# A change to a kernel

A Trainium2 kernel in raw Bass. Each change is traced through the code before it is run; then its result is given, and at the end why.

## The inputs

The reference program's inputs, by name, type and shape:

~~~text
L0_attn_in_features: float32 [2, 2048, 256]
L0_attn_q_proj_weight: float32 [256, 256]
L0_attn_k_proj_weight: float32 [256, 256]
L0_attn_v_proj_weight: float32 [256, 256]
L0_attn_o_proj_weight: float32 [256, 256]
L0_ffn_router_DE: float32 [256, 8]
L0_ffn_w_in_shared_FD: float32 [512, 256]
L0_ffn_w_out_shared_DF: float32 [256, 512]
L0_ffn_w_swiglu_FD: float32 [512, 256]
L0_ffn_w_in_eDF: float32 [8, 256, 512]
L0_ffn_w_swiglu_eDF: float32 [8, 256, 512]
L0_ffn_w_out_eFD: float32 [8, 512, 256]
L1_attn_W: float32 [512, 256]
L1_ffn_W1: float32 [1024, 256]
L1_ffn_b1: float32 [1024]
L1_ffn_W2: float32 [256, 1024]
L1_ffn_b2: float32 [256]
~~~

## The kernel

This version passes the check below. Parts that the changes do not touch are left out, as marked.

~~~python
from contextlib import ExitStack, contextmanager
import concourse.bass as bass
from concourse import mybir
F32 = mybir.dt.float32
F32R = mybir.dt.float32r
BF16 = mybir.dt.bfloat16
I32 = mybir.dt.int32
ALU = mybir.AluOpType
ACT = mybir.ActivationFunctionType
AX = mybir.AxisListType
P = 128
BATCH, SEQ, D = 2, 2048, 256
TOK = BATCH * SEQ
DC = D // P
TILES = TOK // P
TB = 4
BT = TB * P
BLOCKS = TOK // BT
HEADS, DH = 16, D // 16
HG = 4
GROUPS = HEADS // HG
# ... lines 22 to 27 left out
EXPERTS, TOP_K, FF = 8, 2, 512
FC = FF // P
D_FF = 4 * D
# ... lines 31 to 37 stand in the diff
    return handle
def sems(k, stem, names):
    return [sem(k, f"{stem}_{n}") for n in names.split()]
# ... lines 41 to 47 left out
            def _(pool):
                for handle in k["used"]:
                    pool.sem_clear(handle)
# ... lines 51 to 53 left out
def hold(eng, k, sem, value):
    eng.wait_ge(sem, value)
    eng.sem_inc(k["passed"], 1)
def is_first(i):
    return isinstance(i, int) and i == 0
def is_last(i, count):
    return isinstance(i, int) and i == count - 1
def at_least(value):
    return max(value, 0) if isinstance(value, int) else value
def over_blocks(eng, count, body):
    for j in range(2):
        body(j, j, 0)
    if count > 4:
        with eng.Fori(1, count // 2 - 1) as n:
            for j in range(2):
                body(2 * n + j, j, n)
    for j in range(2):
        body(count - 2 + j, j, count // 2 - 1)
# ... lines 72 to 97 left out
def phase_constants(k):
    nc = k["nc"]
    made, picked = sems(k, "constants", "made picked")
    with nc.Block() as block:
        @block.gpsimd
        def _(pool):
# ... lines 104 to 109 left out
            pool.affine_select(out=k["causal"][:, :], in_=k["causal"][:, :], compare_op=ALU.is_ge, fill=-3.0e38,
                               base=0, pattern=[[-1, P]], channel_multiplier=1).then_inc(picked, 1)
            pool.affine_select(out=k["ident"][:, :], in_=k["ident"][:, :], compare_op=ALU.not_equal, fill=1.0,
                               base=0, pattern=[[-1, P]], channel_multiplier=1).then_inc(picked, 1)
            pool.affine_select(out=k["head_sel"][:, :], in_=k["head_sel"][:, :], compare_op=ALU.is_ge, fill=0.0,
                               base=0, pattern=[[-DH, P // DH]], channel_multiplier=1).then_inc(picked, 1)
            pool.wait_ge(picked, 3)
            pool.affine_select(out=k["head_sel"][:, :], in_=k["head_sel"][:, :], compare_op=ALU.is_ge, fill=0.0,
                               base=DH - 1, pattern=[[DH, P // DH]], channel_multiplier=-1).then_inc(picked, 1)
# ... lines 119 to 140 left out
        last = dve.tensor_scalar(out(t), w["X"][:, bass.ds(first + TB * b + t, 1), :], w["moments"][:, j, t, 0:1],
                                 w["rstd"][:, j, t:t + 1], ALU.subtract, ALU.mult)
    last.then_inc(w["xn_ok"], 1)
def phase_qkv(k):
    nc, io = k["nc"], k["io"]
    with ExitStack() as mem:
        def sb(name, shape, dt):
            return mem.enter_context(nc.sbuf_tensor(name, shape, dt))
        def ps(name, shape, dt=F32):
            return mem.enter_context(nc.psum_tensor(name, shape, dt))
# ... lines 151 to 153 left out
        xn = sb("xn1", [P, 2, TB, D], F32)
# ... lines 155 to 164 left out
        over = sb("over", [1, 2, 8], F32)
        zeros = sb("shift_zeros", [P, HEADS * TOK * 3 // P], BF16)
# ... lines 167 to 208 left out
            def _(pool):
                pool.memset(zeros[:, :].bitcast(I32), 0).then_inc(zero_ok, 1)
                pool.wait_ge(zero_ok, 1)
                pool.memset(k["first_stacks"][1][SHIFT_ROWS:P], 1.0).then_inc(zero_ok, 1)
                pool.wait_ge(zero_ok, 2)
                def body(i, j, n):
                    pool.wait_ge(part2_ok, i + 1)
                    wait_past(pool, parts_out[j], 48 * n)
                    pool.tensor_tensor(part3[:, j], rest[:, j], part2[:, j], ALU.subtract).then_inc(part3_ok, 1)
                over_blocks(pool, BLOCKS, body)
# ... lines 219 to 352 left out
    for slots, dst, m in ((Q_SLOTS, Q, 0), (K_SLOTS, K, 1)):
# ... lines 354 to 356 left out
def phase_shift(k):
    nc, io = k["nc"], k["io"]
    QT = SEQ // P
    with ExitStack() as mem:
        def sb(name, shape, dt):
            return mem.enter_context(nc.sbuf_tensor(name, shape, dt))
# ... lines 363 to 378 left out
            def _(sp):
                with where_unsafe(sp):
                    load_stacks(sp, io, 0, 0, Q[:, :, :], K[:, :, :], loaded)
                    with sp.Fori(0, GROUPS - 1) as g:
                        for b in range(BATCH):
                            hold(sp, k, scores_ok, EACH * (BATCH * g + b + 1))
                            load_stacks(sp, io, g + b, 1 - b, Q[:, :, :], K[:, :, :], loaded)
                    sp.wait_ge(scores_ok, EACH * (UNITS - 1))
                    load_stacks(sp, io, GROUPS - 1, 1, Q[:, :, :], K[:, :, :], loaded)
                    sp.wait_ge(loaded, 16 * 12 * UNITS)
# ... lines 389 to 449 left out
def phase_attention(k):
    nc, io = k["nc"], k["io"]
# ... lines 452 to 459 left out
    with ExitStack() as mem:
        def sb(name, shape, dt):
            return mem.enter_context(nc.sbuf_tensor(name, shape, dt))
# ... lines 463 to 472 left out
        ones_ok, zero_ok, v_ok, scores_ok, exp_ok, mask_ok, pv_ok, sums_ok, turned_ok, inv_ok, result_ok = sems(
            k, "attention", "ones_ok zero_ok v_ok scores_ok exp_ok mask_ok pv_ok sums_ok turned_ok inv_ok result_ok")
# ... lines 475 to 478 left out
            def load(eng, u, g, j):
                load_stacks(eng, io, g, j, Q[j], K[j], loaded[j])
                load_shifts(eng, u, j)
# ... lines 482 to 485 left out
                def store(u, j, n):
                    for q in range(SLICES):
                        hold(sp, k, result_ok, SLICES * u + q + 1 + 2)
                        to = io["attended"].rearrange("g b (s t p) c -> (g b) s p t c", p=P, t=TB)
                        sp.dma_start(to[bass.ds(u, 1), q].rearrange("o p t c -> p (o t) c"),
                                     result[:, q % 2].rearrange("p t h d -> p t (h d)")).then_inc(stored[q % 2], 16)
# ... lines 492 to 502 left out
            def _(pool):
                pool.memset(K[1][SHIFT_ROWS:P], 1.0).then_inc(ones_ok, 1)
                pool.wait_ge(ones_ok, 1)
                with pool.Fori(0, UNITS // 2) as n:
                    for j in range(2):
                        u = 2 * n + j
                        for g in DIAG:
                            off = TILE_LIST[g][2]
                            block_of = probs[:, g % PROB_BUFS, :, off:off + P]
                            hold(pool, k, exp_ok, 2 * NT * u + 2 * g + 2 + 2)
                            pool.affine_select(out=block_of, in_=block_of, compare_op=ALU.is_ge, fill=0.0, base=0,
                                               pattern=[[0, HG], [1, P]], channel_multiplier=-1).then_inc(mask_ok, 1)
            @block.scalar
            def _(act):
                act.sem_inc(exp_ok, 2)
                with act.Fori(0, UNITS // 2) as n:
                    for j in range(2):
                        u = 2 * n + j
                        for g, (q, t, off) in enumerate(TILE_LIST):
                            for p in range(2):
                                s = 2 * g + p
                                if p == 0:
                                    act.wait_ge(pv_ok, NT * u + g + 1)
                                act.wait_ge(scores_ok, 2 * NT * u + s + 1)
                                act.activation(probs[:, g % PROB_BUFS, 2 * p:2 * p + 2, off:BT],
                                               ps_s[:, s % SCORE_BUFS, :, off:BT], ACT.Exp).then_inc(exp_ok, 1)
# ... lines 529 to 620 left out
def phase_tokens(k):
    nc, io = k["nc"], k["io"]
    FULL = [P, TB, EXPERTS, EXPERTS]
    RANKS, PLACES, CHOSEN = 12, 6, 7
    with ExitStack() as mem:
        def sb(name, shape, dt):
            return mem.enter_context(nc.sbuf_tensor(name, shape, dt))
        def ps(name, shape, dt=F32):
            return mem.enter_context(nc.psum_tensor(name, shape, dt))
# ... lines 630 to 633 left out
        rows = sb("attended_rows", [P, 2, TB, GROUPS, HG * DH], F32)
        aT_hi, aT_lo = sb("aT_hi", [P, DC, BT], F32R), sb("aT_lo", [P, DC, BT], F32R)
        xn = sb("xn2", [P, 2, TB, D], F32)
# ... lines 637 to 645 left out
        before = sb("before", [P, P], BF16)
        ones = sb("ones_square", [P, P], BF16)
        region_int = sb("region_int", [P, EXPERTS], I32)
        region = sb("region", [P, EXPERTS], F32)
        base = sb("next_row", [P, EXPERTS], F32)
        place = sb("place", [P, TB, EXPERTS], F32)
        picked = sb("picked", [P, TOP_K, TB, EXPERTS], F32)
# ... lines 653 to 665 stand in the diff
        tile_row = sb("tile_row_f", [1, SLOT_TILES], F32)
        end_row = sb("end_row", [1, EXPERTS], I32)
        wi_hi, wi_lo = sb("w_in_hi", [P, DC, FF], F32R), sb("w_in_lo", [P, DC, FF], F32R)
        wg_hi, wg_lo = sb("w_swiglu_hi", [P, DC, FF], F32R), sb("w_swiglu_lo", [P, DC, FF], F32R)
        wo_hi, wo_lo = sb("w_out_hi", [P, FC, D], F32R), sb("w_out_lo", [P, FC, D], F32R)
# ... lines 671 to 684 stand in the diff
        ps_b = ps("ps_places", [P, TB + 1, EXPERTS])
        norm = layer_norm(k, mem, "ln2")
# ... lines 687 to 694 stand in the diff
        mid_ok, gated_ok, silu_ok, h_ok, hi_ok, lo_ok, s_ok, s_used = sems(
            k, "shared", "mid_ok gated_ok silu_ok h_ok hi_ok lo_ok s_ok s_used")
        with nc.Block() as block:
            @block.sync
            def _(sp):
                def load(i):
                    b, t0 = i * BT // SEQ, i * BT % SEQ
                    for g in range(GROUPS):
                        sp.dma_start(rows[:, i % 2, :, g, :],
                                     io["attended"][g, b, t0:t0 + BT, :].rearrange("(t p) c -> p t c", p=P)
                                     ).then_inc(rows_in[i % 2], 16)
                sp.dma_start(w_raw[:, :, :], io["wo"].rearrange("(c p) n -> p c n", p=P)).then_inc(w_in, 16)
                load(0)
                sp.dma_start(r_raw[:, :, :], io["router"].rearrange("(c p) n -> p c n", p=P)).then_inc(w_in, 16)
# ... lines 709 to 721 stand in the diff
                                             ).then_inc(k["experts_in"], 16)
                sp.wait_ge(pad_ok, 1)
                for e in range(EXPERTS):
                    at = sp.value_load(end_row[0:1, e:e + 1], min_val=e * REGION, max_val=e * REGION + TOK)
                    sp.dma_start(io["slots_in"][bass.ds(at, P), :], zeros[:, :]).then_inc(pads_out, 16)
                sp.wait_ge(spare_ok, 16)
                sp.wait_ge(pads_out, 16 * EXPERTS)
            @block.gpsimd
            def _(pool):
                pool.memset(zeros[:, :], 0.0).then_inc(made, 1)
                pool.memset(lower[:, :, :], 1.0).then_inc(made, 1)
                pool.memset(higher[:, :, :], 1.0).then_inc(made, 1)
                pool.memset(before[:, :], 1.0).then_inc(made, 1)
                pool.memset(ones[:, :], 1.0).then_inc(made, 1)
# ... lines 736 to 742 stand in the diff
                                   pattern=[[-1, EXPERTS], [1, EXPERTS]], channel_multiplier=0).then_inc(made, 1)
                pool.affine_select(out=before[:, :], in_=before[:, :], compare_op=ALU.is_gt, fill=0.0, base=0,
                                   pattern=[[1, P]], channel_multiplier=-1).then_inc(made, 1)
                def low(b, f):
                    pool.wait_ge(hi_ok, FC * b + f + 1)
                    pool.tensor_tensor(h_lo[:, f], h[:, f % 2], h_hi[:, f].bitcast(F32), ALU.subtract
                                       ).then_inc(lo_ok, 1)
                def scatter(b, s):
                    r, t = s % TOP_K, s // TOP_K
                    pool.wait_ge(scaled_ok, TOP_K * TB * b + s + 1)
                    pool.indirect_dma_start(
                        out=io["slots_in"],
                        out_offset=bass.IndirectOffsetOnAxis(ap=k["slot"][:, r, TB * b + t:TB * b + t + 1], axis=0),
                        in_=scaled[:, s, :], in_offset=None).then_inc(scattered, 16)
                for b in range(BLOCKS + 1):
                    left = list(range(TOP_K * TB)) if b else []
                    if b:
                        pool.wait_ge(place_step, PLACES * b)
# ... lines 761 to 767 left out
                pool.wait_ge(scattered, 16 * TOP_K * TILES)
            @block.scalar
            def _(act):
                def gates(b):
                    act.wait_ge(rank_step, RANKS * b + RANKS)
                    wait_past(act, scaled_ok, at_least(TOP_K * TB * b))
                    act.activation(gate[:, :, :], score_of[:, :, :], ACT.Sigmoid).then_inc(gate_ok, 1)
# ... lines 775 to 798 left out
            def _(dve):
# ... lines 800 to 806 left out
                def rank_block(b):
                    local = 0
                    def link(op):
                        nonlocal local
                        local += 1
                        op.then_inc(rank_step, 1)
                        dve.wait_ge(rank_step, RANKS * b + local)
# ... lines 814 to 829 left out
                def chosen_scores(b):
                    local = CHOSEN
                    def link(op):
                        nonlocal local
                        local += 1
                        op.then_inc(rank_step, 1)
                        dve.wait_ge(rank_step, RANKS * b + local)
# ... lines 837 to 840 left out
                    wait_past(dve, gate_ok, b)
                    link(dve.tensor_reduce(score_of[:, :, :], picked[:, :, :, :], AX.X, ALU.add))
                    assert local == RANKS
                def place_block(b):
                    local = 0
                    def link(op):
                        nonlocal local
                        local += 1
                        op.then_inc(place_step, 1)
                        dve.wait_ge(place_step, PLACES * b + local)
                    dve.wait_ge(counted, b + 1)
                    link(dve.tensor_tensor(place[:, :, :], ps_b[:, 0:TB, :],
                                           base[:, :].unsqueeze(1).to_broadcast([P, TB, EXPERTS]), ALU.add))
                    link(dve.tensor_tensor(base[:, :], base[:, :], ps_b[:, TB, :], ALU.add))
                    for r in range(TOP_K):
                        link(dve.tensor_tensor(picked[:, r], is_rank[:, r], place[:, :, :], ALU.mult))
                    link(dve.tensor_reduce(place_of[:, :, :], picked[:, :, :, :], AX.X, ALU.add))
                    link(dve.tensor_copy(k["slot"][:, :, bass.ds(TB * b, TB)], place_of[:, :, :]))
                    assert local == PLACES
# ... lines 860 to 868 stand in the diff
                    nonlocal table
                    table += 1
                    op.then_inc(table_step, 1)
                    dve.wait_ge(table_step, table)
                def make_tables():
                    dve.tensor_copy(end_row[:, :], base[0:1, :]).then_inc(pad_ok, 1)
                    link(dve.tensor_tensor(count[:, :], base[:, :], region[:, :], ALU.subtract))
                    link(dve.tensor_scalar(padded[:, :], count[:, :], float(P - 1), None, ALU.add))
# ... lines 877 to 892 stand in the diff
                    link(dve.tensor_tensor(passed_end[:, :, :], tile_start[:, :].unsqueeze(2).to_broadcast(table_shape),
                                           ends[0:1, :].unsqueeze(1).to_broadcast(table_shape), ALU.is_ge))
                    link(dve.tensor_reduce(expert[:, :], passed_end[:, :, :], AX.X, ALU.add))
                    link(dve.tensor_scalar(k["tile_expert"][:, :], expert[:, :], float(EXPERTS - 1), None, ALU.min))
                    link(dve.tensor_tensor(skipped[:, :, :], passed_end[:, :, :],
                                           unused[0:1, :].unsqueeze(1).to_broadcast(table_shape), ALU.mult))
                    link(dve.tensor_reduce(tile_row[:, :], skipped[:, :, :], AX.X, ALU.add))
                    link(dve.tensor_tensor(tile_row[:, :], tile_row[:, :], tile_start[:, :], ALU.add))
                    link(dve.tensor_scalar(k["tile_place"][:, :], tile_row[:, :], 1.0 / P, None, ALU.mult))
                def step(i, j, n):
# ... lines 903 to 919 left out
                    if live(i - 1):
                        for f in range(FC):
# ... lines 922 to 925 left out
                            dve.tensor_tensor(h[:, f % 2], silu[:, f % 2], ps_g[:, :], ALU.mult).then_inc(h_ok, 1)
# ... lines 927 to 933 left out
                    if isinstance(i, int) and i == 0:
                        for n, (raw, hi, lo) in enumerate(zip(s_raws, (wi_hi, wg_hi, wo_hi), (wi_lo, wg_lo, wo_lo))):
                            dve.wait_ge(s_high, n + 1)
                            dve.tensor_tensor(lo[:, :, :], raw, hi[:, :, :].bitcast(F32), ALU.subtract
                                              ).then_inc(s_split, 1)
                dve.sem_inc(s_used, 2)
                dve.wait_ge(w_in, 32)
# ... lines 941 to 947 stand in the diff
                over_steps(dve, step)
            @block.tensor
            def _(pe):
                def turn_a(i, j, n):
                    pe.wait_ge(rows_in[j], 16 * GROUPS * (n + 1))
                    wait_past(pe, x_turn["lo_ok"], at_least(DC * (i - 1)))
                    turn_block(pe, a_turn, i, lambda t, c: rows[:, j, t, 2 * c:2 * c + 2, :].rearrange("p g c -> p (g c)"))
# ... lines 955 to 970 left out
                def scores(i, j):
                    pe.wait_ge(x_turn["lo_ok"], DC * i + DC)
                    wait_past(pe, rank_step, at_least(RANKS * (i - 1) + 2))
# ... lines 974 to 1010 left out
                def step(i, j, n):
# ... lines 1012 to 1019 left out
                    if live(i - 1):
                        scores(i - 1, 1 - j)
                        if isinstance(i, int) and i == 1:
                            pe.wait_ge(s_split, 3)
# ... lines 1024 to 1029 left out
def phase_experts(k):
    nc, io = k["nc"], k["io"]
    with ExitStack() as mem:
        def sb(name, shape, dt):
            return mem.enter_context(nc.sbuf_tensor(name, shape, dt))
        def ps(name, shape, dt=F32):
            return mem.enter_context(nc.psum_tensor(name, shape, dt))
# ... lines 1037 to 1043 stand in the diff
        hT = sb("slot_hT", [P, FC, P], F32)
        y = sb("slot_y", [P, 2, D], F32)
        ps_x, ps_h, ps_y = ps("ps_xT", [P, DC, P]), ps("ps_hT", [P, FC, P]), ps("ps_slot_y", [P, D])
        ps_m, ps_g = ps("ps_slot_mid", [P, 2, FF]), ps("ps_slot_gated", [P, 2, FF])
        w_in = sem(k, "experts_w_in")
# ... lines 1049 to 1055 stand in the diff
                if (n % 3 == 2) == own:
                    eng.wait_ge(w_high, n + 1)
                    eng.tensor_tensor(lo, lo.bitcast(F32), hi.bitcast(F32), ALU.subtract).then_inc(w_low, 1)
        with nc.Block() as block:
            @block.sync
            def _(sp):
                src = io["slots_in"].rearrange("(s p) d -> s p d", p=P)
                def load(i, j):
                    at = sp.value_load(k["tile_place"][0:1, bass.ds(i, 1)], min_val=0, max_val=SLOTS // P - 1)
                    sp.dma_start(rows[:, j, :], src[bass.ds(at, 1)].rearrange("o p d -> p (o d)")
                                 ).then_inc(rows_in[j], 16)
                load(0, 0)
                load(1, 1)
                for e in range(EXPERTS):
# ... lines 1070 to 1087 stand in the diff
            def _(act):
                def turned(i, j):
                    act.wait_ge(x_ok, i + 1)
                    wait_past(act, gated_ok, i)
                    act.activation(xT_hi[:, :, :], ps_x[:, :, :], ACT.Copy).then_inc(x_high, 1)
                def result(i, j, n):
                    act.wait_ge(yps_ok, i + 1)
                    wait_past(act, y_out[j], 16 * n)
                    act.activation(y[:, j], ps_y[:, :], ACT.Copy).then_inc(y_ok, 1)
                def body(i, j, n):
                    act.wait_ge(mid_ok, i + 1)
                    wait_past(act, h_ok, i)
                    act.activation(silu[:, :], ps_m[:, j], ACT.Silu).then_inc(silu_ok, 1)
                    if not is_last(i, SLOT_TILES):
                        turned(i + 1, 1 - j)
                    if not is_first(i):
                        result(i - 1, 1 - j, n - (1 - j))
                act.wait_ge(k["experts_in"], 16 * 2 * EXPERTS)
                for hi, lo in halves:
                    act.activation(hi, lo.bitcast(F32), ACT.Copy).then_inc(w_high, 1)
# ... lines 1108 to 1111 left out
            def _(dve):
# ... lines 1113 to 1116 left out
                def x_rest(i, j):
                    dve.wait_ge(x_high, i + 1)
                    dve.tensor_tensor(xT_lo[:, :, :], ps_x[:, :, :], xT_hi[:, :, :].bitcast(F32), ALU.subtract).then_inc(x_low, 1)
                def body(i, j, n):
                    if not is_first(i):
                        turned(i - 1, 1 - j)
                    dve.wait_ge(silu_ok, i + 1)
                    dve.wait_ge(gated_ok, i + 1)
                    dve.tensor_tensor(h[:, :], silu[:, :], ps_g[:, j], ALU.mult).then_inc(h_ok, 1)
                    if not is_last(i, SLOT_TILES):
                        x_rest(i + 1, 1 - j)
# ... lines 1128 to 1132 left out
            def _(pe):
# ... lines 1134 to 1163 left out
                def body(i, j, n):
                    e = expert_of(i)
                    pe.wait_ge(x_low, i + 1)
                    wait_past(pe, h_ok, at_least(i - 1))
                    expand(i, j, e, ps_m, wi_hi, wi_lo, mid_ok)
                    if not is_first(i):
                        turn_h(i - 1, 1 - j)
                    expand(i, j, e, ps_g, wg_hi, wg_lo, gated_ok)
                    if not is_last(i, SLOT_TILES):
                        turn_x(i + 1, 1 - j, n + j)
                    if not is_first(i):
                        contract(i - 1, 1 - j)
# ... lines 1176 to 1180 left out
SEQ_TILES = SEQ // P
SEQ_BLOCKS = SEQ // BT
def phase_keys(k, b):
    nc, io = k["nc"], k["io"]
    with ExitStack() as mem:
        def sb(name, shape, dt):
            return mem.enter_context(nc.sbuf_tensor(name + str(b), shape, dt))
        def ps(name, shape, dt=F32):
            return mem.enter_context(nc.psum_tensor(name + str(b), shape, dt))
        w_raw = sb("kv_raw", [P, DC, 2 * D], F32)
        w_hi, w_lo = sb("kv_hi", [P, DC, 2 * D], F32R), sb("kv_lo", [P, DC, 2 * D], F32R)
        back = None if b else sb("back", [P, 2, TOP_K, TB, D], F32)
        xn = sb("xn3", [P, SEQ_BLOCKS, TB, D], F32)
        ps_t, ps_k, ps_v = ps("ps_x3", [P, DC, BT]), ps("ps_k3", [P, DC, BT]), ps("ps_v3", [P, TB, D])
        if b:
            size, gamma = sb("abs_sum", [P, 2], F32), sb("gamma", [P, 2], F32)
# ... lines 1197 to 1201 left out
        w_in, w_split, sum_ok, k_ok, k_hi, k_lo, v_ok, v_hi, v_lo = sems(
            k, f"keys{b}", "w_in w_split sum_ok k_ok k_hi k_lo v_ok v_hi v_lo")
        back_in = [sems(k, f"back_in{b}_{n}", "even odd") for n in range(TOP_K)]
        mlp_in, size_ok, summed, ones_ok, gamma_ok = sems(k, f"ternary{b}", "mlp_in size_ok summed ones_ok gamma_ok")
        T0 = b * SEQ_TILES
        def v_rest(eng, i):
            for g in range(2):
                eng.wait_ge(v_hi, 2 * i + g + 1)
                t = TB * i + 2 * g
                full = v_raw[:, g] if b else ps_v[:, 2 * g:2 * g + 2, :]
                eng.tensor_tensor(k["v_lo"][:, t:t + 2, :], full, k["v_hi"][:, t:t + 2, :].bitcast(F32), ALU.subtract).then_inc(v_lo, 1)
# ... lines 1213 to 1219 stand in the diff
            @block.gpsimd
            def _(pool):
                def residual(i):
                    x = k["X"][:, T0 + TB * i:T0 + TB * i + TB, :]
                    pool.wait_ge(norm["xn_ok"], i + 1)
                    pool.tensor_tensor(x, x, xn[:, i], ALU.add).then_inc(k["residual_ok"], 1)
# ... lines 1226 to 1247 stand in the diff
                    high_parts(act, x_turn, i, lambda c: k["qT_hi"][:, c, i * BT:(i + 1) * BT])
                norm_root(act, norm, 0, 0)
                q_high(0)
                norm_root(act, norm, 1, 1)
                for i in range(SEQ_BLOCKS):
# ... lines 1253 to 1269 left out
                if b:
                    act.wait_ge(mlp_in, 32)
                    for m in range(2):
                        if m:
                            act.wait_ge(size_ok, m)
                        act.activation(absolute[:, :], k["mlp_raw"][m].rearrange("p c n -> p (c n)"), ACT.Abs,
                                       accum_out=size[:, m:m + 1]).then_inc(size_ok, 1)
            @block.vector
            def _(dve):
                def normed(i):
                    j = i % 2
# ... lines 1281 to 1287 stand in the diff
                    norm_apply(dve, norm, i, j, lambda t: xn[:, i, t:t + 1, :], T0)
                def split():
# ... lines 1290 to 1301 left out
                for i in range(SEQ_BLOCKS):
                    at = slice(i * BT, (i + 1) * BT)
                    for c in range(DC):
                        dve.wait_ge(k_hi, DC * i + c + 1)
                        dve.tensor_tensor(k["kT_lo"][:, c, at], ps_k[:, c], k["kT_hi"][:, c, at].bitcast(F32),
                                          ALU.subtract).then_inc(k_lo, 1)
# ... lines 1308 to 1313 left out
                if b:
                    dve.wait_ge(summed, 1)
                    dve.tensor_scalar(gamma[:, :], ps_g[:, :], 1.0 / (D * D_FF), EPS, ALU.mult, ALU.add).then_inc(gamma_ok, 1)
                    dve.wait_ge(gamma_ok, 1)
                    for n, sign in enumerate((0.5, -0.5)):
                        dve.tensor_scalar(k["half_gamma"][:, n, :], gamma[:, :], sign, None, ALU.mult).then_inc(gamma_ok, 1)
            @block.tensor
            def _(pe):
# ... lines 1322 to 1345 left out
                if b:
                    pe.wait_ge(ones_ok, 1)
                    pe.wait_ge(size_ok, 2)
                    pe.matmul(ps_g[:, :], ones[:, :], size[:, :], start=True, stop=True).then_inc(summed, 1)
CUTS = SEQ_TILES // 4
CUT = D * D_FF // P // CUTS
def phase_attend(k, b):
    nc, io = k["nc"], k["io"]
    with ExitStack() as mem:
        def sb(name, shape, dt):
            return mem.enter_context(nc.sbuf_tensor(name + str(b), shape, dt))
        def ps(name, shape, dt=F32):
            return mem.enter_context(nc.psum_tensor(name + str(b), shape, dt))
# ... lines 1359 to 1366 left out
        back = None if b else sb("next_back", [P, TOP_K, SEQ_TILES, D], F32)
        ps_s, ps_t, ps_o = ps("ps_s3", [P, SEQ]), ps("ps_p3", [P, 2, TB, P]), ps("ps_o3", [P, 2, BT])
        s_ok, masked_ok, chunk_ok, top_ok, neg_ok, exp_ok = sems(
            k, f"attend{b}", "s_ok masked_ok chunk_ok top_ok neg_ok exp_ok")
        t_ok, hi_ok, lo_ok, pv_ok, total_ok, inv_ok, used_ok = sems(
# ... lines 1372 to 1375 left out
        back_in = [] if b else sems(k, "next_rows_in", "first second third fourth")
        T0 = b * SEQ_TILES
        PARTS = [(q, g, min(TB, q + 1 - g)) for q in range(SEQ_TILES) for g in range(0, q + 1, TB)]
# ... lines 1379 to 1405 stand in the diff
                    m, at = n // 2 // CUTS, n // 2 % CUTS * CUT
                    raw = k["mlp_raw"][m].rearrange("p c n -> p (c n)")[:, at:at + CUT]
# ... lines 1408 to 1416 left out
                def soften(q):
                    for n in OF[q]:
                        _, g, m = PARTS[n]
                        dve.wait_ge(s_ok, n + 1)
                        if n == OF[q][-1]:
                            diag = ps_s[:, q * P:(q + 1) * P]
                            dve.tensor_tensor(diag, diag, k["causal"][:, :], ALU.add).then_inc(masked_ok, 1)
# ... lines 1424 to 1426 left out
                    dve.wait_ge(chunk_ok, OF[q][-1] + 1)
                    dve.tensor_reduce(top[:, q:q + 1], chunk_top[:, q, 0:len(OF[q])], AX.X, ALU.max).then_inc(top_ok, 1)
                    dve.wait_ge(top_ok, q + 1)
                    dve.tensor_scalar(neg_top[:, q:q + 1], top[:, q:q + 1], -1.0, None, ALU.mult).then_inc(neg_ok, 1)
                def lows(n):
                    dve.wait_ge(hi_ok, n + 1)
                    m = PARTS[n][2]
                    dve.tensor_tensor(pT_lo[:, n % 2, 0:m], ps_t[:, n % 2, 0:m], pT_hi[:, n % 2, 0:m].bitcast(F32),
                                      ALU.subtract).then_inc(lo_ok, 1)
# ... lines 1436 to 1456 left out
            def _(act):
# ... lines 1458 to 1466 left out
                def high(n):
# ... lines 1468 to 1523 left out
def phase_mlp(k):
    nc, io = k["nc"], k["io"]
    FC4 = D_FF // P
    with ExitStack() as mem:
        def sb(name, shape, dt):
            return mem.enter_context(nc.sbuf_tensor(name, shape, dt))
        def ps(name, shape, dt=F32):
            return mem.enter_context(nc.psum_tensor(name, shape, dt))
# ... lines 1532 to 1534 left out
        xn = sb("xn4", [P, 2, TB, D], F32)
# ... lines 1536 to 1544 left out
        y_out = sems(k, "y_out", "even odd")
        with nc.Block() as block:
            @block.sync
            def _(sp):
                sp.dma_start(b1[:, :], io["b1"]).then_inc(b_in, 16)
                sp.dma_start(b2[:, :], io["b2"].to_broadcast([P, D])).then_inc(b_in, 16)
                out = io["out"].rearrange("(n p) d -> p n d", p=P)
                for i in range(BLOCKS):
                    sp.wait_ge(y_ok, 2 * i + 2)
                    sp.dma_start(out[:, TB * i:TB * i + TB, :], y[:, i % 2]).then_inc(y_out[i % 2], 16)
                for j in range(2):
                    sp.wait_ge(y_out[j], 16 * (BLOCKS // 2))
            @block.gpsimd
            def _(pool):
                def body(i, j, n):
                    for f in range(FC4):
                        at = FC4 * i + f
                        pool.wait_ge(h_ok, at + 1)
                        pool.tensor_tensor(h_lo[:, j, f], h[:, f % 2], h_hi[:, j, f].bitcast(F32), ALU.subtract
                                           ).then_inc(lo_ok, 1)
                over_blocks(pool, BLOCKS, body)
            @block.scalar
            def _(act):
# ... lines 1568 to 1570 left out
                def body(i, j, n):
                    if not is_last(i, BLOCKS):
                        norm_root(act, norm, i + 1, 1 - j)
                    wait_past(act, yps_ok, at_least(2 * (i - 1)))
                    for f in range(FC4):
                        act.wait_ge(hps_ok, FC4 * i + f + 1)
                        act.activation(h_hi[:, j, f], ps_h[:, f % 3], ACT.Relu, bias=b1[:, f:f + 1]).then_inc(hi_ok, 1)
                        if f == 6 and not is_last(i, BLOCKS):
                            high_parts(act, x_turn, i + 1, lambda c: xT_hi[:, 1 - j, c])
                over_blocks(act, BLOCKS, body)
            @block.vector
            def _(dve):
# ... lines 1583 to 1593 left out
                def body(i, j, n):
# ... lines 1595 to 1620 left out
            def _(pe):
# ... lines 1622 to 1636 left out
                def body(i, j, n):
# ... lines 1638 to 1653 left out
def program(nc, io):
    io = dict(io)
    def scratch(name, shape, dt):
        return nc.dram_tensor(name, shape, dt, kind="Internal").ap()
# ... lines 1658 to 1665 stand in the diff
        k["X"] = ctx.enter_context(nc.sbuf_tensor("X", [P, TILES, D], F32))
        k["ident"] = ctx.enter_context(nc.sbuf_tensor("ident", [P, P], F32))
        k["causal"] = ctx.enter_context(nc.sbuf_tensor("causal", [P, P], F32))
        k["head_sel"] = ctx.enter_context(nc.sbuf_tensor("head_sel", [P, P // DH], BF16))
# ... lines 1670 to 1676 stand in the diff
            k["V"] = mem.enter_context(nc.sbuf_tensor("V", [P, GROUPS, TILES, HG, DH + 1], F32))
            k["first_stacks"] = [mem.enter_context(nc.sbuf_tensor(name, [P, HG, SEQ], BF16)) for name in ("Q_even", "K_even")]
            k["loaded"] = sems(k, "unit_loaded", "even odd")
# ... lines 1680 to 1683 left out
        with ExitStack() as mem, semaphores(k):
            k["we_in"] = mem.enter_context(nc.sbuf_tensor("we_in", [P, EXPERTS, DC, FF], F32R))
            k["we_swiglu"] = mem.enter_context(nc.sbuf_tensor("we_swiglu", [P, EXPERTS, DC, FF], F32R))
# ... lines 1687 to 1689 left out
        k["mlp_ternary"] = [ctx.enter_context(nc.sbuf_tensor("w1_ternary", [P, DC, D_FF], F32R))[:, :, :],
                            ctx.enter_context(nc.sbuf_tensor("w2_ternary", [P, D_FF // P, D], F32R))[:, :, :]]
        with semaphores(k):
            for b in range(BATCH):
              with ExitStack() as mem:
                  def sb(name, shape, dt=F32R):
                      return mem.enter_context(nc.sbuf_tensor(name + str(b), shape, dt))
# ... lines 1697 to 1725 left out
    io = {name: nc.dram_tensor(name, a.shape, mybir.dt.from_np(a.dtype), kind="ExternalInput").ap()
          for name, a in arrays.items()}
# ... lines 1728 to 1731 left out
~~~

## The check

Each version is built for the chip and then run in the instruction-level simulator with its race detector on. The run must end, and the outputs must be finite and agree with the reference within bounds. A version can fail by a data race, a semaphore race, a deadlock, NaN or inf, wrong values, a read of memory that it has not written, or a refusal by the build. The simulator fills memory that was never written with NaN and refuses most reads of bytes that still belong to an earlier tile.

## Change 1, to the kernel above

~~~diff
--- before.py
+++ after.py
@@ -31,7 +31,7 @@
 SLOT_TILES = TOP_K * TOK // P + EXPERTS
 REGION = TOK + P
 SLOTS = EXPERTS * REGION + EXPERTS * P
-OUT_SLOTS = SLOT_TILES * P
+ROW = D + 1
 def sem(k, name):
     handle = k["sem_ctx"].enter_context(k["nc"].semaphore(name))
     k["used"].append(handle)
@@ -653,13 +653,15 @@
         place_of = sb("place_of", [P, TOP_K, TB], F32)
         score_of = sb("score_of", [P, TOP_K, TB], F32)
         gate = sb("gate", [P, TOP_K, TB], F32)
-        scaled = sb("scaled_rows", [P, TOP_K * TB, D], F32)
+        scaled = sb("scaled_rows", [P, TOP_K * TB, ROW], F32)
+        home_int = sb("home_row_int", [P, TB, TOP_K], I32)
+        spare_int = sb("spare_row_int", [P, 1], I32)
         count = sb("count", [P, EXPERTS], F32)
         padded = sb("padded_int", [P, EXPERTS], I32)
         room = sb("room", [P, EXPERTS], F32)
         ends = sb("ends", [P, EXPERTS], F32)
         unused = sb("unused_rows", [P, EXPERTS], F32)
-        zeros = sb("zero_row", [P, D], F32)
+        zeros = sb("zero_row", [P, ROW], F32)
         start_int = sb("tile_start_int", [1, SLOT_TILES], I32)
         tile_start = sb("tile_start", [1, SLOT_TILES], F32)
         expert = sb("tile_expert_f", [1, SLOT_TILES], F32)
@@ -671,14 +673,10 @@
         silu = sb("silu", [P, 2, BT], F32)
         h = sb("h_shared", [P, 2, BT], F32)
         w_raw = silu[:, 0, :].rearrange("p (c n) -> p c n", c=DC)
-        s_raws = (h[:, :, :], scaled[:, 0:4, :].rearrange("p s d -> p (s d)").rearrange("p (c n) -> p c n", c=DC),
-                  scaled[:, 4:8, :])
-        moved, out_row, moved_sum = (silu[:, :, :].rearrange("p n t -> p (n t)")[:, at:at + size] for at, size in (
-            (0, TOP_K * TILES * (EXPERTS - 1)), (512, TOP_K * TILES), (512 + TOP_K * TILES, TOP_K * TILES)))
-        moved = moved.rearrange("p (s e) -> p s e", e=EXPERTS - 1)
         passed_end, skipped = (a[0:1, :, :].rearrange("p n t -> p (n t)")[:, 0:SLOT_TILES * EXPERTS].rearrange(
             "p (s e) -> p s e", e=EXPERTS) for a in (silu, h))
         h_hi, h_lo = sb("h_hi", [P, FC, BT], F32R), sb("h_lo", [P, FC, BT], F32R)
+        s_raws = (h[:, :, :], k["we_swiglu"][:, EXPERTS - 1].bitcast(F32), xn[:, 1])
         ps_t, ps_y = ps("ps_turned", [P, DC, BT]), ps("ps_rows", [P, TB, D])
         ps_m, ps_g = ps("ps_mid", [P, BT]), ps("ps_gated", [P, BT])
         ps_r = ps("ps_router", [P, TB, 2, EXPERTS])
@@ -687,8 +685,8 @@
         a_turn, x_turn = turner(k, "a_turn", ps_t), turner(k, "x2_turn", ps_t)
         w_in, w_split, y_ok, added_ok, r_ok, r_used = sems(k, "out_projection", "w_in w_split y_ok added_ok r_ok r_used")
         rows_in = sems(k, "rows_in", "even odd")
-        made, rank_step, chosen_ok, counted, place_step, gate_ok, scaled_ok = sems(
-            k, "route", "made rank_step chosen_ok counted place_step gate_ok scaled_ok")
+        made, tagged, rank_step, counted, place_step, gate_ok, scaled_ok = sems(
+            k, "route", "made tagged rank_step counted place_step gate_ok scaled_ok")
         table_step, spare_ok, pad_ok, pads_out = sems(k, "table", "table_step spare_ok pad_ok pads_out")
         scattered = sem(k, "scattered")
         s_in, s_high, s_split = sems(k, "shared", "w_in w_high w_split")
@@ -709,13 +707,14 @@
                 load(1)
                 for name, raw in zip(("w_in_shared", "w_swiglu", "w_out_shared"), s_raws):
                     sp.dma_start(raw, io[name].rearrange("(c p) n -> p c n", p=P)).then_inc(s_in, 16)
-                sp.wait_ge(made, 1)
+                sp.wait_ge(tagged, 1)
                 sp.dma_start(io["slots_in"][EXPERTS * REGION:SLOTS, :].rearrange("(n p) d -> p n d", p=P),
-                             zeros[:, :].unsqueeze(1).to_broadcast([P, EXPERTS, D])).then_inc(spare_ok, 16)
+                             zeros[:, :].unsqueeze(1).to_broadcast([P, EXPERTS, ROW])).then_inc(spare_ok, 16)
                 for i in range(2, BLOCKS):
                     sp.wait_ge(a_turn["ps_ok"], i - 1)
                     load(i)
                     if i == 3:
+                        sp.wait_ge(s_split, 3)
                         for name, w in (("w_in_e", k["we_in"]), ("w_swiglu_e", k["we_swiglu"])):
                             for e in range(EXPERTS):
                                 sp.dma_start(w[:, e].bitcast(F32), io[name][e].rearrange("(c p) f -> p c f", p=P)
@@ -736,7 +735,10 @@
                 pool.iota(region_int[:, :], pattern=[[REGION, EXPERTS]], base=0, channel_multiplier=0).then_inc(made, 1)
                 pool.iota(start_int[:, :], pattern=[[P, SLOT_TILES]], base=0,
                           channel_multiplier=0).then_inc(made, 1)
-                pool.wait_ge(made, 7)
+                pool.iota(home_int[:, :, :], pattern=[[P, TB], [TOK, TOP_K]], base=-BT, channel_multiplier=1
+                          ).then_inc(made, 1)
+                pool.iota(spare_int[:, :], pattern=[[0, 1]], base=TOP_K * TOK, channel_multiplier=1).then_inc(made, 1)
+                pool.wait_ge(made, 9)
                 pool.affine_select(out=lower[:, :, :], in_=lower[:, :, :], compare_op=ALU.is_gt, fill=0.0, base=0,
                                    pattern=[[1, EXPERTS], [-1, EXPERTS]], channel_multiplier=0).then_inc(made, 1)
                 pool.affine_select(out=higher[:, :, :], in_=higher[:, :, :], compare_op=ALU.is_ge, fill=0.0, base=0,
@@ -860,9 +862,12 @@
                 def scale_rows(b, j):
                     dve.wait_ge(gate_ok, b + 1)
                     wait_past(dve, scattered, 16 * TOP_K * TB * b)
+                    dve.wait_ge(tagged, b + 2)
+                    homes = scaled[:, :, D:ROW]
+                    dve.tensor_scalar(homes, homes, float(BT), None, ALU.add).then_inc(tagged, 1)
                     for s in range(TOP_K * TB):
                         r, t = s % TOP_K, s // TOP_K
-                        dve.tensor_scalar(scaled[:, s, :], xn[:, j, t, :], gate[:, r, t:t + 1], None,
+                        dve.tensor_scalar(scaled[:, s, 0:D], xn[:, j, t, :], gate[:, r, t:t + 1], None,
                                           ALU.mult).then_inc(scaled_ok, 1)
                 table = 0
                 def link(op):
@@ -877,16 +882,6 @@
                     link(dve.tensor_scalar(padded[:, :], padded[:, :], -P, None, ALU.bitwise_and))
                     link(dve.tensor_copy(room[:, :], padded[:, :]))
                     link(dve.tensor_scalar(unused[:, :], room[:, :], -1.0, float(REGION), ALU.mult, ALU.add))
-                    slots = k["slot"][:, :, :].rearrange("p r t -> p (r t)")
-                    slot_shape = [P, TOP_K * TILES, EXPERTS - 1]
-                    link(dve.tensor_copy(out_row[:, :], slots))
-                    link(dve.tensor_tensor(moved[:, :, :], out_row[:, :].unsqueeze(2).to_broadcast(slot_shape),
-                                           region[:, 1:EXPERTS].unsqueeze(1).to_broadcast(slot_shape), ALU.is_ge))
-                    link(dve.tensor_tensor(moved[:, :, :], moved[:, :, :],
-                                           unused[:, 0:EXPERTS - 1].unsqueeze(1).to_broadcast(slot_shape), ALU.mult))
-                    link(dve.tensor_reduce(moved_sum[:, :], moved[:, :, :], AX.X, ALU.add))
-                    link(dve.tensor_tensor(out_row[:, :], out_row[:, :], moved_sum[:, :], ALU.subtract))
-                    link(dve.tensor_copy(k["out_slot"][:, :, :].rearrange("p r t -> p (r t)"), out_row[:, :]))
                     link(dve.tensor_tensor_scan(ends[:, :], room[:, :], zeros[:, 0:EXPERTS], 0.0, ALU.add, ALU.add))
                     dve.wait_ge(lo_ok, FC * BLOCKS)
                     table_shape = [1, SLOT_TILES, EXPERTS]
@@ -941,7 +936,10 @@
                 split_weights(dve, w_raw[:, :, :], w_hi[:, :, :], w_lo[:, :, :], w_split, 0)
                 split_weights(dve, r_raw[:, :, :], router[:, :, 0, :], router[:, :, 1, :], w_split, 2)
                 a_low(0)
-                dve.wait_ge(made, 10)
+                dve.wait_ge(made, 12)
+                dve.tensor_copy(zeros[:, D:ROW], spare_int[:, :]).then_inc(tagged, 1)
+                dve.tensor_copy(scaled[:, :, D:ROW], home_int[:, :, :].rearrange("p t r -> p (t r)").unsqueeze(2)
+                                ).then_inc(tagged, 1)
                 dve.tensor_copy(region[:, :], region_int[:, :])
                 dve.tensor_copy(base[:, :], region_int[:, :])
                 link(dve.tensor_copy(tile_start[:, :], start_int[:, :]))
@@ -1037,7 +1035,8 @@
         wi_lo, wg_lo = k["we_in"], k["we_swiglu"]
         wi_hi, wg_hi = sb("we_in_hi", [P, EXPERTS, DC, FF], F32R), sb("we_swiglu_hi", [P, EXPERTS, DC, FF], F32R)
         wo = sb("we_out", [P, EXPERTS, FC, D], F32)
-        rows = sb("slot_rows", [P, 2, D], F32)
+        rows = sb("slot_rows", [P, 2, ROW], F32)
+        home = sb("home_row", [P, 2, 1], I32)
         xT_hi, xT_lo = sb("slot_xT_hi", [P, DC, P], F32R), sb("slot_xT_lo", [P, DC, P], F32R)
         silu = sb("slot_silu", [P, FF], F32)
         h = sb("slot_h", [P, FF], F32)
@@ -1049,7 +1048,7 @@
         rows_in, y_out = sems(k, "slot_rows_in", "even odd"), sems(k, "slot_y_out", "even odd")
         x_ok, x_high, x_low, mid_ok, gated_ok, silu_ok, h_ok, hps_ok, hT_ok, yps_ok, y_ok = sems(
             k, "slot", "x_ok x_high x_low mid_ok gated_ok silu_ok h_ok hps_ok hT_ok yps_ok y_ok")
-        w_high, w_low = sems(k, "experts_split", "high low")
+        w_high, w_low, home_ok = sems(k, "experts", "w_high w_low home_ok")
         halves = [(hi[:, e], lo[:, e]) for e in range(EXPERTS) for hi, lo in ((wi_hi, wi_lo), (wg_hi, wg_lo))]
         def low_weights(eng, own):
             for n, (hi, lo) in enumerate(halves):
@@ -1070,18 +1069,26 @@
                     sp.dma_start(wo[:, e], io["w_out_e"][e].rearrange("(c p) f -> p c f", p=P)).then_inc(w_in, 16)
                 with sp.Fori(0, SLOT_TILES // 2 - 1) as n:
                     for j in range(2):
+                        hold(sp, k, home_ok, 2 * n + j + 1)
                         hold(sp, k, x_ok, 2 * n + j + 1)
                         load(2 * n + j + 2, j)
             @block.gpsimd
             def _(pool):
                 low_weights(pool, True)
-                dst = io["slots_out"].rearrange("(s p) d -> s p d", p=P)
-                def store(i, j, n):
+                def find_home(i, j, n):
+                    if not isinstance(i, int) or i > 1:
+                        hold(pool, k, y_out[j], 16 * n)
+                    hold(pool, k, rows_in[j], 16 * n + 16)
+                    pool.tensor_copy(home[:, j], rows[:, j, D:ROW]).then_inc(home_ok, 1)
+                def body(i, j, n):
+                    if not is_last(i, SLOT_TILES):
+                        find_home(i + 1, 1 - j, n + j)
+                    hold(pool, k, home_ok, i + 1)
                     hold(pool, k, y_ok, i + 1)
-                    pool.dma_start(dst[bass.ds(i, 1)].rearrange("o p d -> p (o d)"), y[:, j, :]).then_inc(y_out[j], 16)
-                with pool.Fori(0, SLOT_TILES // 2) as n:
-                    for j in range(2):
-                        store(2 * n + j, j, n)
+                    pool.indirect_dma_start(out=io["routed"], out_offset=bass.IndirectOffsetOnAxis(ap=home[:, j], axis=0),
+                                            in_=y[:, j, :], in_offset=None).then_inc(y_out[j], 16)
+                find_home(0, 0, 0)
+                over_blocks(pool, SLOT_TILES, body)
                 for j in range(2):
                     pool.wait_ge(y_out[j], 16 * (SLOT_TILES // 2))
             @block.scalar
@@ -1213,7 +1220,18 @@
         with nc.Block() as block:
             @block.sync
             def _(sp):
+                def load(i):
+                    for r in range(TOP_K):
+                        sp.dma_start(back[:, i % 2, r], io["routed"][TOK * r:TOK * r + TOK, :].rearrange(
+                            "(n p) d -> p n d", p=P)[:, T0 + TB * i:T0 + TB * i + TB, :]).then_inc(back_in[r][i % 2], 16)
+                if not b:
+                    load(0)
                 sp.dma_start(w_raw[:, :, :], io["w_kv"].rearrange("(c p) n -> p c n", p=P)).then_inc(w_in, 16)
+                if not b:
+                    load(1)
+                    for i in range(2, SEQ_BLOCKS):
+                        sp.wait_ge(sum_ok, 2 * i - 2)
+                        load(i)
                 if b:
                     for m, name in enumerate(("w1", "w2")):
                         sp.dma_start(k["mlp_raw"][m], io[name].rearrange("(c p) n -> p c n", p=P)).then_inc(mlp_in, 16)
@@ -1226,22 +1244,9 @@
                 if b:
                     pool.memset(ones[:, :], 1.0).then_inc(ones_ok, 1)
                 for i in range(SEQ_BLOCKS):
+                    residual(i)
                     if b:
-                        residual(i)
                         v_rest(pool, i)
-                        continue
-                    if i >= 2:
-                        pool.wait_ge(sum_ok, 2 * i - 2)
-                    for r in range(TOP_K):
-                        for t in range(TB):
-                            T = T0 + TB * i + t
-                            pool.indirect_dma_start(
-                                out=back[:, i % 2, r, t, :], out_offset=None, in_=io["slots_out"],
-                                in_offset=bass.IndirectOffsetOnAxis(ap=k["out_slot"][:, r, T:T + 1], axis=0)
-                            ).then_inc(back_in[r][i % 2], 16)
-                if not b:
-                    for i in range(SEQ_BLOCKS):
-                        residual(i)
             @block.scalar
             def _(act):
                 def q_high(i):
@@ -1281,7 +1286,7 @@
                     x = k["X"][:, T0 + TB * i:T0 + TB * i + TB, :]
                     if not b:
                         for r in range(TOP_K):
-                            dve.wait_ge(back_in[r][j], 16 * TB * (i // 2 + 1))
+                            dve.wait_ge(back_in[r][j], 16 * (i // 2 + 1))
                             dve.tensor_tensor(x, x, back[:, j, r], ALU.add).then_inc(sum_ok, 1)
                             dve.wait_ge(sum_ok, 2 * i + r + 1)
                     norm_measure(dve, norm, i, j, T0)
@@ -1379,27 +1384,24 @@
         OF = [[n for n, part in enumerate(PARTS) if part[0] == q] for q in range(SEQ_TILES)]
         with nc.Block() as block:
             if not b:
+                @block.sync
+                def _(sp):
+                    for i in range(SEQ_BLOCKS):
+                        sp.wait_ge(pv_ok, OF[TB * i // 2][-1] + 1)
+                        for r in range(TOP_K):
+                            at = T0 + SEQ_TILES + TB * i
+                            sp.dma_start(back[:, r, TB * i:TB * i + TB, :], io["routed"][TOK * r:TOK * r + TOK, :].rearrange(
+                                "(n p) d -> p n d", p=P)[:, at:at + TB, :]).then_inc(back_in[i], 16)
                 @block.gpsimd
                 def _(pool):
-                    def gather(t):
-                        for r in range(TOP_K):
-                            T = T0 + SEQ_TILES + t
-                            pool.indirect_dma_start(
-                                out=back[:, r, t, :], out_offset=None, in_=io["slots_out"],
-                                in_offset=bass.IndirectOffsetOnAxis(ap=k["out_slot"][:, r, T:T + 1], axis=0)
-                            ).then_inc(back_in[t // TB], 16)
                     def add(i):
-                        pool.wait_ge(back_in[i], 16 * TOP_K * TB)
+                        pool.wait_ge(back_in[i], 16 * TOP_K)
                         x = k["X"][:, T0 + SEQ_TILES + TB * i:T0 + SEQ_TILES + TB * i + TB, :]
                         for r in range(TOP_K):
                             pool.tensor_tensor(x, x, back[:, r, TB * i:TB * i + TB, :], ALU.add).then_inc(summed, 1)
                             pool.wait_ge(summed, TOP_K * i + r + 1)
-                    for t in range(SEQ_TILES):
-                        pool.wait_ge(pv_ok, OF[min(t, SEQ_TILES - TB)][-1] + 1)
-                        gather(t)
-                        if t > TB and t % TB == 1:
-                            add(t // TB - 1)
-                    add(SEQ_BLOCKS - 1)
+                    for i in range(SEQ_BLOCKS):
+                        add(i)
             @block.vector
             def _(dve):
                 def ternary(n):
@@ -1658,8 +1660,8 @@
     io["qk"] = scratch("qk_parts", (3, BATCH, 2, GROUPS, HG * DH, SEQ), BF16)
     io["shift"] = scratch("shift_parts", (3, GROUPS, BATCH, HG, SEQ), BF16)
     io["attended"] = scratch("attended", (GROUPS, BATCH, SEQ, HG * DH), F32)
-    io["slots_in"] = scratch("slots_in", (SLOTS, D), F32)
-    io["slots_out"] = scratch("slots_out", (OUT_SLOTS, D), F32)
+    io["slots_in"] = scratch("slots_in", (SLOTS, ROW), F32)
+    io["routed"] = scratch("routed_rows", (TOP_K * TOK + P, D), F32)
     with ExitStack() as ctx:
         k = {"nc": nc, "io": io}
         k["passed"], k["residual_ok"] = (ctx.enter_context(nc.semaphore(name)) for name in ("passed", "residual_ok"))
@@ -1670,7 +1672,6 @@
         k["eps"] = ctx.enter_context(nc.sbuf_tensor("eps", [P, 1], F32))
         k["unsafe"] = ctx.enter_context(nc.sbuf_tensor("unsafe", [1, 1], I32))
         k["slot"] = ctx.enter_context(nc.sbuf_tensor("slot", [P, TOP_K, TILES], I32))
-        k["out_slot"] = ctx.enter_context(nc.sbuf_tensor("out_slot", [P, TOP_K, TILES], I32))
         k["tile_expert"] = ctx.enter_context(nc.sbuf_tensor("tile_expert", [1, SLOT_TILES], I32))
         k["tile_place"] = ctx.enter_context(nc.sbuf_tensor("tile_place", [1, SLOT_TILES], I32))
         with ExitStack() as mem, semaphores(k):
~~~

### Trace

1. Hunks in order.
- `OUT_SLOTS` goes, `ROW = D + 1 = 257` comes.
- `scaled` and `zeros` widen to 257. `home_int` and `spare_int` are new.
- `s_raws` moves to `h`, `k["we_swiglu"][:, 7]` and `xn[:, 1]`. The `moved`/`out_row` views go.
- `chosen_ok` becomes `tagged`.
- SP waits `tagged` 1, and `s_split` 3 at i == 3.
- Pool gets two iotas and `made` 9. `scale_rows` updates column 256. The out-slot table code goes.
- DVE waits `made` 12 and writes the tags.
- Experts: `rows` 257 wide, `home`, `home_ok`, and an indirect scatter into `routed`.
- Keys and attend: plain SP loads from `routed` replace the Pool gathers.
- Scratch shapes change and `k["out_slot"]` goes.

2. Counts on `made`. Memsets of zeros, lower, higher, before and ones give 5. Iotas of region, start, home and spare give 9. Three affine_selects give 12. Pool waits 9 and DVE waits 12, so both match. The DVE wait also puts the zeros memset before the column write.

3. Counts on `tagged`. The zeros copy gives 1 and the scaled copy 2. `scale_rows(0)` waits 2 and raises it to 3, block 1 waits 3, and block 7 waits 9. SP waits 1, met by the zeros copy because VectorE is strict FIFO. Can DVE reach that copy without SP's later work? It needs `w_in` 32 and `a_low(0)`, fed by `load(0)` and the weight DMAs, all issued before SP's wait. No cycle.

4. Tag values. `home_int` is -512 + p + 128t + 4096r. After `+ float(BT)` at block b it is 512b + 128t + p + 4096r. The flattening `p (t r)` gives s = 2t + r, which agrees with `r, t = s % TOP_K, s // TOP_K`. Spare tags are 8192 + p, below the 8320 rows of `routed`, and exact in fp32. Could the update overwrite tags still being scattered? `wait_past(dve, scattered, 16 * TOP_K * TB * b)` stands before it. Pool's scatter waits `scaled_ok`, raised by later ops on the same in-order VectorE, so the tags are written by then.

5. New homes of the shared weights. Shapes: `w_swiglu` gives [128,2,512], equal to `we_swiglu[:, 7]`; w_out_shared gives [128,4,256], equal to `xn[:, 1]`. The expert DMA overwrites `we_swiglu[:, 7]` only after `sp.wait_ge(s_split, 3)`. DVE produces that in step 0 after `s_high` 3, so both readers are finished. That needs only DMAs that SP issues before this wait, so SP cannot block itself. Block 1's normalisation writes `xn[:, 1]`; the splits are in DVE's step 0. The line calling `norm_apply` is left out, so its exact step is unseen. With j = 0 in step 0 the printed shape fits `xn[:, 0]` there.

6. Removed table block. `moved` and `out_row` have no printed reader left. `zeros[:, 0:EXPERTS]` in the scan is still zero, since only column 256 changed. `table_step` is counted dynamically by `link`. No printed line uses `chosen_ok`.

7. Rows into `slots_in`. Spare, pad and scatter DMAs all move 257 columns into a 257-column tensor. A partial expert tile with m real rows takes pads with tags 8192 to 8192 + 127 - m. Every tag within one tile is therefore unique, as the Trainium skill's DMA page requires of an indirect scatter. A pad row's first 256 columns are zero, so nothing non-finite arises there.

8. Experts pipeline; SLOT_TILES = 64 + 8 = 72. `find_home(0)` waits `rows_in[0]` 16 and gives `home_ok` 1. body(0): `find_home(1,1,0)` gives 2, then store 0 after `y_ok` 1. body(1): `find_home(2,0,1)` waits `y_out[0]` 16, then store 1. body(34): n = 17, `find_home(35,1,17)` waits `y_out[1]` 272, the 17 odd stores 1 to 33. body(70): `find_home(71,1,35)` waits `y_out[1]` 560, store 69 included. body(71) calls none. The closing waits are 576 each, for 36 stores each.

9. Is a cycle possible? SP's load 2 needs `home_ok` 1 and `x_ok` 1. Load 4 needs `home_ok` 3, which needs store 0, hence `y_ok` 1 from ACT body(1) after `turned(2)`. That needs load 2 only. The chain moves forward. `rows[:, j]` is overwritten only after both holds, so the tag is read first. `home[:, j]` is rewritten only after its earlier store's `y_out`.

10. Do two stores hit the same rows? Real tags are all distinct, but all spare tiles use 8192 + p. Store i is issued after `find_home(i+1)`, which waits for store i-1; this orders stores 0 to 70. Store 71 has no such wait. `home_ok` 72 depends on `y_out[1]` 560, and ACT's `result(71)` on the same. So store 70 (even) can be in flight. Total padded tiles are at most 71, so tile 71 is always spare. Tile 70 is spare or holds pads unless expert 7's final tile there is full. Both usually write zeros to rows 8192 + p, and the DMA page says two DMAs on one queue are not ordered.

11. Weight of that. The values are equal and nobody reads rows from 8192 up, so output is unaffected. Only the detector can object, and only if it resolves the rows of indirect writes. The passing code already leaves eight indirect scatters per block unordered on `slots_in`, beside the spare-row DMA. Therefore whole-tensor marking is not in force. Those are disjoint rows, though, so they do not show what happens to equal rows. The doubt stays open.

12. Operands. `pool.tensor_copy(home[:, j], rows[:, j, D:ROW])` is SBUF to SBUF, [128,1] fp32 to int32, exact. `home[:, j]` is a [128,1] offset. Pool touches no PSUM.

13. Keys. `load(i)` puts token tiles T0+4i..+3 of half r in `back[:, i % 2, r]`, shape [128,4,256]. One DMA per semaphore use: `16 * (i // 2 + 1)` gives 16, 16, 32, 32. Reuse waits `sum_ok` 2i-2: 2 at i = 2 and 4 at i = 3, exactly both additions of block i-2. Pool's `residual(i)` still waits `xn_ok`. The experts phase waited all `y_out`, so `routed` is landed.

14. Attend. SP gates on OF[0], OF[2], OF[4] and OF[6]. Two DMAs per `back_in[i]` give 32 = 16 * TOP_K. Slots of `back` are distinct, and `summed` counts stay 2i + r + 1. Whether a left-out line declares another sync body is unseen.

15. Space. Tokens gain some 72 bytes per partition and experts 16, against 256 released by `out_slot`. One semaphore is added in experts. Nothing is pressed.

16. Forecast: a pass is the likelier result. The riskiest new access is the scatter through `home[:, j]`, closed by `hold(pool, k, home_ok, i + 1)` and by the `y_out` hold in `find_home`. The remaining danger is a write-write race of stores 70 and 71 on the dump rows, should the detector track indirect rows.

Verdict before the run: it passes the check (chance of passing: 64 in 100).

### Result

The version failed with a data race.

~~~text
RaceCondition: Single-core race (core 0)
WRITE(routed_rows) without proper synchronization with prior op WRITE(routed_rows) that updates slot_y_out_even to 576, but this WRITE only waited on slot_y_out_even >= 560. Both are SDMA packets (numbered per (queue, engine) ring, over the whole run, in the order their producers registered them): prior is packet #134 on SWDGE queue 0 (qPoolDynamic) engine 0; current is packet #135 on SWDGE queue 0 (qPoolDynamic) engine 0: same ring (engine 0), but no packet from #134 up to (not including) #135 carries DMB or WB, and a bit on the later packet itself orders nothing before it. Remedy: DMB or WB  [cut]
Prior Instruction I-8032 :  PL DMACopy out=[dt.float32@routed_rows_set:[[256, 8320], [1, 256]]] in=[dt.float32@slot_y_set:[[512, 128], [1, 256]], dt.int32@home_row_set:[[2, 128], [1, 1]], R[Pool_last_index_8030]] queue=qPoolDynamic mode=Copy oob_is_err=True cce_op=AluOpType.bypass single_packet=False ant_dge_precooked=False  update:S[slot_y_out_even]+=16
Current Instruction I-8039 :  PL DMACopy out=[dt.float32@routed_rows_set:[[256, 8320], [1, 256]]] in=[dt.float32@slot_y_set+256:[[512, 128], [1, 256]], dt.int32@home_row_set+1:[[2, 128], [1, 1]], R[Pool_last_index_8037]] queue=qPoolDynamic mode=Copy oob_is_err=True cce_op=AluOpType.bypass single_packet=False ant_dge_precooked=False  update:S[slot_y_out_odd]+=16
~~~

## Trying a fix

Step 10 found this: I-8032 is store 70, raising `slot_y_out_even` to 576, and I-8039 is store 71, reading `slot_y_set+256` and having waited only for 560. The final `body` skips `find_home`, so it must itself wait for 576 before the scatter.

~~~diff
--- before.py
+++ after.py
@@ -1084,4 +1084,6 @@
                     if not is_last(i, SLOT_TILES):
                         find_home(i + 1, 1 - j, n + j)
+                    else:
+                        hold(pool, k, y_out[1 - j], 16 * (n + j))
                     hold(pool, k, home_ok, i + 1)
                     hold(pool, k, y_ok, i + 1)
~~~

In `body(71)`, n is 35 and j is 1, so the new hold waits for `y_out[0]` at 16 * 36 = 576, which all 36 even stores supply. Store 70 is issued earlier and needs nothing from store 71, so no cycle arises. Every earlier store already waits for its predecessor. The remaining risk is a fault in the later keys or attend blocks that this race hid, perhaps one resting on left-out lines; their printed counts agree. Chance of passing: 88 in 100.

The patched version passed the check.

The run confirms that the one added hold clears the message and hides no second fault from the check; the patched version was not run on a chip. The patch cures the fault with a real completion wait, and the whole change stays. The only order it adds is that store 71 starts after store 70 has completed. The hold could as well stand right before the scatter, after the one on `y_ok`.

## Why change 1 failed

Being on one queue or ring does not order two writes. The message names a barrier bit (DMB or WB) that could order them, and finds none on these packets. The Trainium skill's DMA page says that such bits are set inside the descriptor generators, and that the order a kernel author has is a wait on the completion semaphore of the earlier DMA. Store 71 lacked that wait.

The code indicates that only the checker objects: the rows that coincide carry results of zero inputs, real tags are distinct, and the loads from `routed` stop below row 8192. No chip run shows this.

The trace in hindsight. Step 10 had the pair, the missing wait and the shared rows right. Step 11 is also right that the output is unaffected and that only the detector can object, but a data race fails the check whatever the values. It left open whether the detector resolves indirect rows, and step 16 wrongly forecast a pass on that doubt.

Step 11's comparison with the scatters into `slots_in` speaks against whole-tensor marking, and as the step says it does not show what happens to equal rows. The reported race adds that: disjoint rows passed and shared rows did not, so the detector likely compares rows.

Step 16 is right that its two holds close the `home[:, j]` access. Its ranking was wrong: the riskiest access was the write into `routed`, which the `y_out` hold in `find_home` leaves open at the last store, as step 8's "body(71) calls none" implies.

To carry over. When successive indirect scatters share dump rows and each store's order rests on a wait inside the prefetch for the next trip, check the last trip, where the prefetch is skipped; equal or unread values do not excuse the overlap from a race check.
